# Layer-0 attention/GRU pipeline: moving the layer-norm tail and layer-1 projection of each row tile into the following slot

A Trainium2 kernel in raw Bass, reviewed for correctness before it was run.

## The reference

~~~python
import numpy as np
import jax
import jax.numpy as jnp
def _softmax(x, axis=-1):
    return jax.nn.softmax(x, axis=axis)
def _gelu(x):
    return jax.nn.gelu(x, approximate=True)
def _silu(x):
    return jax.nn.silu(x)
def _sigmoid(x):
    return jax.nn.sigmoid(x)
def _layernorm(x, axis=-1, eps=1e-05):
    m = jnp.mean(x, axis=axis, keepdims=True)
    v = jnp.var(x, axis=axis, keepdims=True)
    return (x - m) / jnp.sqrt(v + eps)
def _scatter_add(tgt, idx, src, axis=0):
    return tgt.at[idx].add(src)
def _segment_sum(src, seg, n):
    return jax.ops.segment_sum(src, seg, n)
kernel_name = 'mk_adj_preln_d2_adj_r2_1492f6'
def setup_inputs(seed: int=0):
    np.random.seed(seed)
    _w = jnp.asarray
    def _rec_inputs():
        import jax
        import jax.numpy as jnp
        _gk = jax.random.key(seed)
        x = -0.0005207 + 1.001 * jax.random.normal(jax.random.fold_in(_gk, 1), (8192, 128), jnp.float32)
        _a = jax.random.bernoulli(jax.random.fold_in(_gk, 2), 0.000244141, (8192, 8192))
        _a = jnp.logical_or(_a, jnp.swapaxes(_a, -1, -2))
        _a = jnp.logical_or(_a, jnp.eye(8192, dtype=bool))
        _af = _a.astype(jnp.float32)
        adj = _af
        return (x, adj)
    x, adj = _rec_inputs()
    def _L0_gnn_setup():
        import jax, jax.numpy as jnp
        import numpy as np
        NEG_INF = -9000000000000000.0
        ALPHA = 0.2
        key = jax.random.key(seed)
        ks = jax.random.split(key, 8)
        N, F = (4096, 128)
        h = jax.random.normal(ks[0], (N, F), dtype=jnp.float32)
        adj = jax.random.randint(ks[1], (N, N), 0, 2).astype(jnp.float32)
        W = jax.random.normal(ks[2], (F, F), dtype=jnp.float32) * 0.05
        a = jax.random.normal(ks[3], (2 * F, 1), dtype=jnp.float32) * 0.05
        w_ih = jax.random.normal(ks[4], (3 * F, F), dtype=jnp.float32) * 0.05
        w_hh = jax.random.normal(ks[5], (3 * F, F), dtype=jnp.float32) * 0.05
        b_ih = jax.random.normal(ks[6], (3 * F,), dtype=jnp.float32) * 0.05
        b_hh = jax.random.normal(ks[7], (3 * F,), dtype=jnp.float32) * 0.05
        return {'h': h, 'adj': adj, 'W': W, 'a': a, 'w_ih': w_ih, 'w_hh': w_hh, 'b_ih': b_ih, 'b_hh': b_hh}
    _L0_gnn_all = _L0_gnn_setup()
    _L0_gnn_in = {k: v for k, v in _L0_gnn_all.items() if k in ('W', 'a', 'w_ih', 'w_hh', 'b_ih', 'b_hh')}
    del _L0_gnn_all
    def _L1_gnn_setup():
        import jax, jax.numpy as jnp
        import numpy as np
        N_NODES = 8192
        D_FEAT = 128
        key = jax.random.key(seed)
        k1, k2, k3 = jax.random.split(key, 3)
        x = jax.random.normal(k1, (N_NODES, D_FEAT), dtype=jnp.float32)
        adj_matrix = jax.random.uniform(k2, (N_NODES, N_NODES), dtype=jnp.float32) / N_NODES
        W = jax.random.normal(k3, (D_FEAT, D_FEAT), dtype=jnp.float32) / np.sqrt(D_FEAT)
        b = jnp.zeros((D_FEAT,), dtype=jnp.float32)
        return {'x': x, 'adj_matrix': adj_matrix, 'W': W, 'b': b}
    _L1_gnn_all = _L1_gnn_setup()
    _L1_gnn_in = {k: v for k, v in _L1_gnn_all.items() if k in ('W', 'b')}
    del _L1_gnn_all
    return {'x': x, 'adj': adj, 'L0_gnn_W': _L0_gnn_in['W'], 'L0_gnn_a': _L0_gnn_in['a'], 'L0_gnn_w_ih': _L0_gnn_in['w_ih'], 'L0_gnn_w_hh': _L0_gnn_in['w_hh'], 'L0_gnn_b_ih': _L0_gnn_in['b_ih'], 'L0_gnn_b_hh': _L0_gnn_in['b_hh'], 'L1_gnn_W': _L1_gnn_in['W'], 'L1_gnn_b': _L1_gnn_in['b']}
def reference(x, adj, L0_gnn_W, L0_gnn_a, L0_gnn_w_ih, L0_gnn_w_hh, L0_gnn_b_ih, L0_gnn_b_hh, L1_gnn_W, L1_gnn_b):
    import jax
    import jax.numpy as jnp
    def _L0_gnn_ref(h, adj, W, a, w_ih, w_hh, b_ih, b_hh):
        import jax, jax.numpy as jnp
        import numpy as np
        NEG_INF = -9000000000000000.0
        ALPHA = 0.2
        F_out = W.shape[1]
        Wh = h @ W
        src = Wh @ a[:F_out]
        dst = Wh @ a[F_out:]
        e = jax.nn.leaky_relu(src + dst.T, ALPHA)
        att = jnp.where(adj > 0, e, NEG_INF)
        att = jax.nn.softmax(att, axis=1)
        h_prime = att @ Wh
        gi = h_prime @ w_ih.T + b_ih
        gh = h @ w_hh.T + b_hh
        i_r, i_z, i_n = jnp.split(gi, 3, axis=1)
        h_r, h_z, h_n = jnp.split(gh, 3, axis=1)
        r = jax.nn.sigmoid(i_r + h_r)
        z = jax.nn.sigmoid(i_z + h_z)
        n = jnp.tanh(i_n + r * h_n)
        return (1.0 - z) * n + z * h
    def _L1_gnn_ref(x, adj_matrix, W, b):
        import jax, jax.numpy as jnp
        import numpy as np
        N_NODES = 8192
        D_FEAT = 128
        h = jnp.einsum('nd,ed->ne', x, W) + b
        return jnp.matmul(adj_matrix, h)
    h = jnp.maximum(_layernorm(x, axis=-1), 0.0)
    x = x + _L0_gnn_ref(h, adj, L0_gnn_W, L0_gnn_a, L0_gnn_w_ih, L0_gnn_w_hh, L0_gnn_b_ih, L0_gnn_b_hh)
    h = jnp.maximum(_layernorm(x, axis=-1), 0.0)
    x = x + _L1_gnn_ref(h, adj, L1_gnn_W, L1_gnn_b)
    return x
_drawn_inputs = setup_inputs
def setup_inputs(seed=0):
    import zlib
    import numpy as np
    out = dict(_drawn_inputs(seed))
    spreads = {'L1_gnn_b': (0.0, 0.1)}
    factors = {'L0_gnn_a': 8.0, 'L0_gnn_b_hh': 4.693}
    for name, (base, spread) in spreads.items():
        noise = np.random.default_rng([zlib.crc32(name.encode()), seed]).standard_normal(out[name].shape)
        drawn = base * np.exp(spread * noise) if base else spread * noise
        out[name] = jnp.asarray(drawn.astype(out[name].dtype))
    for name, factor in factors.items():
        out[name] = (out[name] * factor).astype(out[name].dtype)
    return out
~~~

## The kernel before

This version passed the check below.

~~~python
from contextlib import ExitStack
import concourse.bass as bass
from concourse import mybir
N = 8192
F = 128
P = 128
NT = N // P
CH = 2048
NC = N // CH
GC = 512
NG = N // GC
GPC = CH // GC
NB = 4
LAG = 2
CREDIT = 1
SLOPE = 0.2
NEG = 9000000000000000.0
LEAST = -3.0e38
EPS = 1e-5
f32 = mybir.dt.float32
ALU = mybir.AluOpType
ACT = mybir.ActivationFunctionType
AX = mybir.AxisListType
def general_path(nc, x, adj, w, a, w_ih, w_hh, b_ih, b_hh, w1, b1, out):
    x_t = x.rearrange("(t p) f -> t p f", p=P)
    out_t = out.rearrange("(t p) f -> t p f", p=P)
    adj_t = adj.rearrange("(t p) n -> t p n", p=P)
    ctx = ExitStack()
    with ctx:
        def sb(name, shape, dt=f32):
            return ctx.enter_context(nc.sbuf_tensor("g_" + name, shape, dt))
        def ps(name):
            return ctx.enter_context(nc.psum_tensor("g_" + name, [P, 512], f32))
        def sem(name):
            return ctx.enter_context(nc.semaphore("g_" + name))
        H = sb("H", [P, NT, F])
        WH = sb("WH", [P, NT, F + 2])
        DB = sb("DB", [P, N])
        A = [sb(f"A{b}", [P, CH]) for b in range(2)]
        Z = [sb(f"Z{b}", [P, N]) for b in range(2)]
        PT = [sb(f"PT{b}", [P, GC]) for b in range(NB)]
        ident = sb("ident", [P, P])
        ones = sb("ones", [1, P])
        wext = sb("wext", [P, F + 2])
        wab = sb("wab", [P, P])
        wT = sb("wT", [P, F])
        w1T = sb("w1T", [P, F])
        acol = sb("acol", [P, 2])
        wihT = sb("wihT", [P, 3 * F])
        whhT = sb("whhT", [P, 3 * F])
        raw = Z[0][:, 0:7 * F].rearrange("p (c f) -> p c f", f=F)
        brow = Z[1][0:1, 0:7 * F]
        bsum = Z[1][0:1, 7 * F:9 * F]
        bias = sb("bias", [P, 4 * F])
        b1b = sb("b1b", [P, F])
        epst = sb("epst", [P, 1])
        stat = sb("stat", [P, 6])
        mv = sb("mv", [P, 2])
        std = sb("std", [P, 1])
        rstd = sb("rstd", [P, 1])
        hs = sb("hs", [P, F])
        xt = sb("xt", [P, F])
        hp = sb("hp", [P, F])
        gT = sb("gT", [P, 2 * F])
        gs = sb("gs", [P, 4 * F])
        rz = sb("rz", [P, 2 * F])
        nn = sb("nn", [P, F])
        tmp = sb("tmp", [P, F])
        x1s = sb("x1s", [P, F])
        ve = sb("ve", [P, 1])
        half = sb("half", [P, 1])
        scol = sb("scol", [P, 1])
        mx4 = sb("mx4", [P, NC])
        mx = sb("mx", [P, 1])
        mxs = sb("mxs", [P, 1])
        nm = sb("nm", [P, 1])
        rs = [sb(f"rs{b}", [P, NC]) for b in range(2)]
        rsum = sb("rsum", [P, 1])
        rden = sb("rden", [P, 1])
        x1_dram = nc.dram_tensor("x_after_layer_0", [N, F], f32)
        x1_t = x1_dram.ap().rearrange("(t p) f -> t p f", p=P)
        TP = [ps(f"TP{b}") for b in range(NB)]
        TG = ps("TG")
        GP = ps("GP")
        OP = ps("OP")
        s_in, s_id, s_tr, s_cp, s_v = (sem(n) for n in ("w_in", "w_id", "w_tr", "w_cp", "w_v"))
        with nc.Block() as block:
            @block.sync
            def _(sp):
                sp.dma_start(H[:, :, :], x.rearrange("(t p) f -> p t f", p=P)).then_inc(s_in, 16)
                sp.dma_start(raw[:, 0, :], w).then_inc(s_in, 16)
                sp.dma_start(raw[:, 1:4, :], w_ih.rearrange("(c p) f -> p c f", p=P)).then_inc(s_in, 16)
                sp.dma_start(raw[:, 4:7, :], w_hh.rearrange("(c p) f -> p c f", p=P)).then_inc(s_in, 16)
                sp.dma_start(w1T[:, :], w1).then_inc(s_in, 16)
                for c in range(2):
                    sp.dma_start(acol[:, c:c + 1], a[c * F:(c + 1) * F, :]).then_inc(s_in, 16)
                sp.dma_start(brow[0:1, 0:3 * F], b_ih.rearrange("(o n) -> o n", o=1)).then_inc(s_in, 16)
                sp.dma_start(brow[0:1, 3 * F:6 * F], b_hh.rearrange("(o n) -> o n", o=1)).then_inc(s_in, 16)
                sp.dma_start(brow[0:1, 6 * F:7 * F], b1.rearrange("(o n) -> o n", o=1)).then_inc(s_in, 16)
            @block.gpsimd
            def _(pool):
                nc.gpsimd.memset(ident[:, :], 0.0).then_inc(s_id, 1)
                nc.gpsimd.memset(ones[:, :], 1.0).then_inc(s_id, 1)
                nc.gpsimd.memset(epst[:, :], EPS).then_inc(s_id, 1)
                nc.gpsimd.memset(half[:, :], -0.5).then_inc(s_id, 1)
                pool.wait_ge(s_id, 4)
                nc.gpsimd.affine_select(out=ident[:, :], in_=ident[:, :], compare_op=ALU.not_equal, fill=1.0,
                                        base=0, pattern=[[-1, P]], channel_multiplier=1).then_inc(s_id, 1)
            @block.tensor
            def _(pe):
                pe.wait_ge(s_in, 160)
                pe.wait_ge(s_id, 5)
                for k in range(8):
                    src = raw[:, k, :] if k < 7 else w1T[:, :]
                    bank = (TP[0], TP[1])[k // 4]
                    ins = nc.tensor.transpose(bank[:, (k % 4) * F:(k % 4 + 1) * F], src, ident[:, :])
                ins.then_inc(s_tr, 1)
                pe.wait_ge(s_cp, 4)
                nc.tensor.matmul(TG[:, 0:2], wT[:, :], acol[:, :], start=True, stop=True).then_inc(s_tr, 1)
                pe.wait_ge(s_v, 1)
                nc.tensor.matmul(GP[:, 0:2 * F], ones[:, :], bsum[0:1, :], start=True, stop=True)
                nc.tensor.matmul(GP[:, 2 * F:3 * F], ones[:, :], brow[0:1, 2 * F:3 * F], start=True, stop=True)
                nc.tensor.matmul(GP[:, 3 * F:4 * F], ones[:, :], brow[0:1, 5 * F:6 * F], start=True, stop=True)
                nc.tensor.matmul(OP[:, 0:F], ones[:, :], brow[0:1, 6 * F:7 * F], start=True,
                                 stop=True).then_inc(s_tr, 1)
            @block.vector
            def _(dve):
                dve.wait_ge(s_in, 160)
                nc.vector.tensor_tensor(bsum[0:1, :], brow[0:1, 0:2 * F], brow[0:1, 3 * F:5 * F], ALU.add).then_inc(s_v, 1)
                dve.wait_ge(s_tr, 1)
                nc.vector.tensor_copy(wT[:, :], TP[0][:, 0:F]).then_inc(s_cp, 1)
                nc.vector.tensor_copy(wihT[:, :], TP[0][:, F:4 * F]).then_inc(s_cp, 1)
                nc.vector.tensor_copy(whhT[:, :], TP[1][:, 0:3 * F]).then_inc(s_cp, 1)
                nc.vector.tensor_copy(w1T[:, :], TP[1][:, 3 * F:4 * F]).then_inc(s_cp, 1)
                nc.vector.tensor_copy(wext[:, 0:F], raw[:, 0, :]).then_inc(s_v, 1)
                dve.wait_ge(s_tr, 2)
                nc.vector.tensor_copy(wext[:, F:F + 2], TG[:, 0:2]).then_inc(s_v, 1)
                nc.vector.tensor_copy(wab[:, :], TG[:, 1:2].to_broadcast([P, P])).then_inc(s_v, 1)
                dve.wait_ge(s_tr, 3)
                nc.vector.tensor_copy(bias[:, :], GP[:, :]).then_inc(s_v, 1)
                nc.vector.tensor_copy(b1b[:, :], OP[:, 0:F]).then_inc(s_v, 1)
        n_dve, n_std, n_hs, n_tr, n_hT, n_mm, n_wh = (
            sem(n) for n in ("n_dve", "n_std", "n_hs", "n_tr", "n_hT", "n_mm", "n_wh"))
        with nc.Block() as block:
            @block.vector
            def _(dve):
                dve.sem_inc(n_wh, CREDIT)
                with dve.Fori(0, NT) as t:
                    nc.vector.bn_stats(stat[:, :], H[:, t, :]).then_inc(n_dve, 1)
                    dve.drain()
                    nc.vector.bn_aggr(mv[:, :], stat[:, :]).then_inc(n_dve, 1)
                    dve.wait_ge(n_std, t + 1)
                    nc.vector.reciprocal(rstd[:, :], std[:, :]).then_inc(n_dve, 1)
                    dve.wait_ge(n_dve, t * 4 + 3)
                    dve.wait_ge(n_tr, CREDIT + t)
                    nc.vector.tensor_scalar(hs[:, :], H[:, t, :], mv[:, 0:1], rstd[:, :], ALU.subtract,
                                            ALU.mult).then_inc(n_dve, 1)
                    dve.wait_ge(n_dve, t * 4 + 4)
                    nc.vector.tensor_scalar(hs[:, :], hs[:, :], 0.0, None, ALU.max).then_inc(n_hs, 1)
                    dve.wait_ge(n_hs, t + 1)
                    nc.vector.tensor_scalar(H[:, t, :], hs[:, :], 1.0, None, ALU.mult)
                    dve.wait_ge(n_mm, CREDIT + t + 1)
                    nc.vector.tensor_scalar(WH[:, t, :], GP[:, 0:F + 2], 1.0, None, ALU.mult)
                    nc.vector.tensor_copy(DB[:, bass.ts(t, P)], GP[:, 2 * F:3 * F]).then_inc(n_wh, 1)
            @block.scalar
            def _(act):
                act.sem_inc(n_hT, CREDIT)
                with act.Fori(0, NT) as t:
                    act.wait_ge(n_dve, t * 4 + 2)
                    nc.scalar.activation(std[:, :], mv[:, 1:2], ACT.Sqrt, bias=epst[:, :]).then_inc(n_std, 1)
                    act.wait_ge(n_tr, CREDIT + t + 1)
                    act.wait_ge(n_mm, CREDIT + t)
                    nc.scalar.activation(gT[:, 0:F], TG[:, 0:F], ACT.Copy).then_inc(n_hT, 1)
            @block.tensor
            def _(pe):
                pe.sem_inc(n_tr, CREDIT)
                pe.sem_inc(n_mm, CREDIT)
                with pe.Fori(0, NT) as t:
                    pe.wait_ge(n_hs, t + 1)
                    pe.wait_ge(n_hT, CREDIT + t)
                    nc.tensor.transpose(TG[:, 0:F], hs[:, :], ident[:, :]).then_inc(n_tr, 1)
                    pe.wait_ge(n_hT, CREDIT + t + 1)
                    pe.wait_ge(n_wh, CREDIT + t)
                    nc.tensor.matmul(GP[:, 0:F + 2], gT[:, 0:F], wext[:, :], start=True, stop=True)
                    nc.tensor.matmul(GP[:, 2 * F:3 * F], wab[:, :], gT[:, 0:F], start=True,
                                     stop=True).then_inc(n_mm, 1)
        a_in = [sem(f"a_in{b}") for b in range(2)]
        a_v = [sem(f"a_v{b}") for b in range(2)]
        a_max = sem("a_max")
        a_ms = sem("a_ms")
        a_x = sem("a_x")
        a_l = sem("a_l")
        a_p = sem("a_p")
        a_tr = sem("a_tr")
        a_pt = sem("a_pt")
        a_mm = sem("a_mm")
        g_v, g_a, g_p, g_r = sem("g_v"), sem("g_a"), sem("g_p"), sem("g_r")
        x_in, x_out = sem("x_in"), sem("x_out")
        KM, KV, KA, KP = 3, 18, 4, 4
        def wait(eng, s, value):
            if not isinstance(value, int) or value > 0:
                eng.wait_ge(s, value)
        def slots(eng, slot, first, last):
            for T in range(first, 3):
                slot(T, T % 2)
            with eng.Fori(0, (NT - 4) // 2) as k:
                for d in range(3, 5):
                    slot(k * 2 + d, d % 2)
            for T in range(NT - 1, last + 1):
                slot(T, T % 2)
        with nc.Block() as block:
            @block.sync
            def _(sp):
                def slot(T, u, static=True):
                    if not (isinstance(T, int) and T >= NT):
                        for c in range(NC):
                            wait(sp, a_v[c % 2], T * 2 + c // 2)
                            sp.dma_start(A[c % 2][:, :], adj_t[T, :, c * CH:(c + 1) * CH]).then_inc(a_in[c % 2], 16)
                    if isinstance(T, int) and T < 2:
                        if T == 0:
                            sp.dma_start(xt[:, :], x_t[0, :, :]).then_inc(x_in, 16)
                        return
                    sp.wait_ge(g_v, (T - 2) * KV + 12)
                    sp.dma_start(x1_t[T - 2, :, :], x1s[:, :]).then_inc(x_out, 16)
                    if not (isinstance(T, int) and T > NT):
                        sp.dma_start(xt[:, :], x_t[T - 1, :, :]).then_inc(x_in, 16)
                slots(sp, slot, 0, NT + 1)
                sp.wait_ge(x_out, NT * 16)
            @block.vector
            def _(dve):
                def mask(e, u, c):
                    b = c % 2
                    if c == 0:
                        wait(dve, a_tr, (e - 1) * NG)
                        nc.vector.tensor_scalar(scol[:, :], WH[:, e, F:F + 1], 1.0, None, ALU.mult)
                    dve.wait_ge(a_in[b], (e * 2 + c // 2 + 1) * 16)
                    nc.vector.tensor_scalar(A[b][:, :], A[b][:, :], 0.0, -NEG, ALU.is_le, ALU.mult)
                    dve.drain()
                    nc.vector.tensor_tensor_reduce(out=Z[u][:, c * CH:(c + 1) * CH], in0=A[b][:, :],
                                                   in1=DB[:, c * CH:(c + 1) * CH], scale=1.0, scalar=LEAST,
                                                   op0=ALU.add, op1=ALU.max,
                                                   accum_out=mx4[:, c:c + 1]).then_inc(a_v[b], 1)
                def maximum(e, u):
                    wait(dve, a_v[1], (e + 1) * 2)
                    nc.vector.tensor_reduce(mx[:, :], mx4[:, :], AX.X, ALU.max).then_inc(a_max, 1)
                def shift(e):
                    dve.wait_ge(a_ms, e + 1)
                    nc.vector.scalar_tensor_tensor(nm[:, :], mxs[:, :], SLOPE, mxs[:, :], ALU.mult,
                                                   ALU.max).then_inc(a_max, 1)
                    dve.wait_ge(a_max, e * KM + 2)
                    nc.vector.tensor_scalar(nm[:, :], nm[:, :], -1.0, None, ALU.mult).then_inc(a_max, 1)
                def leaky(e, u, c):
                    dve.wait_ge(a_x, e * NC + c + 1)
                    z = Z[u][:, c * CH:(c + 1) * CH]
                    nc.vector.scalar_tensor_tensor(z, z, SLOPE, z, ALU.mult, ALU.max).then_inc(a_l, 1)
                def gru(g, part):
                    def after(n):
                        dve.wait_ge(g_v, g * KV + n)
                    def done(ins):
                        ins.then_inc(g_v, 1)
                    if part == 0:
                        dve.wait_ge(a_p, (g + 1) * NC)
                        done(nc.vector.tensor_reduce(rsum[:, :], rs[g_par[0]][:, :], AX.X, ALU.add))
                        after(1)
                        done(nc.vector.reciprocal(rden[:, :], rsum[:, :]))
                        nc.vector.tensor_scalar(hs[:, :], H[:, g, :], 1.0, None, ALU.mult)
                        after(2)
                        dve.wait_ge(a_mm, (g + 1) * NG)
                        done(nc.vector.tensor_scalar(hp[:, :], OP[:, 0:F], rden[:, :], None, ALU.mult))
                    elif part == 1:
                        dve.wait_ge(g_p, g * KP + 2)
                        done(nc.vector.tensor_tensor(gs[:, :], GP[:, :], bias[:, :], ALU.add))
                    elif part == 2:
                        dve.wait_ge(g_a, g * KA + 2)
                        done(nc.vector.tensor_scalar(rz[:, :], rz[:, :], 0.5, 0.5, ALU.mult, ALU.add))
                        after(5)
                        done(nc.vector.tensor_tensor(tmp[:, :], rz[:, 0:F], gs[:, 3 * F:4 * F], ALU.mult))
                        after(6)
                        done(nc.vector.tensor_tensor(tmp[:, :], tmp[:, :], gs[:, 2 * F:3 * F], ALU.add))
                    elif part == 3:
                        dve.wait_ge(g_a, g * KA + 3)
                        done(nc.vector.tensor_tensor(tmp[:, :], hs[:, :], nn[:, :], ALU.subtract))
                        after(8)
                        done(nc.vector.tensor_tensor(tmp[:, :], tmp[:, :], rz[:, F:2 * F], ALU.mult))
                        after(9)
                        done(nc.vector.tensor_tensor(tmp[:, :], tmp[:, :], nn[:, :], ALU.add))
                        after(10)
                        done(nc.vector.tensor_scalar(tmp[:, :], tmp[:, :], 1.0, None, ALU.mult))
                        after(11)
                        dve.wait_ge(x_in, (g + 1) * 16)
                        wait(dve, x_out, g * 16)
                        done(nc.vector.tensor_tensor(x1s[:, :], tmp[:, :], xt[:, :], ALU.add))
                        after(12)
                        done(nc.vector.bn_stats(stat[:, :], x1s[:, :]))
                        dve.drain()
                        done(nc.vector.bn_aggr(mv[:, :], stat[:, :]))
                        after(14)
                        done(nc.vector.tensor_scalar(ve[:, :], mv[:, 1:2], EPS, None, ALU.add))
                    elif part == 4:
                        dve.wait_ge(g_r, g + 1)
                        done(nc.vector.tensor_scalar(hp[:, :], x1s[:, :], mv[:, 0:1], rstd[:, :], ALU.subtract,
                                                     ALU.mult))
                        after(16)
                        done(nc.vector.tensor_scalar(hp[:, :], hp[:, :], 0.0, None, ALU.max))
                    else:
                        dve.wait_ge(g_p, g * KP + 4)
                        done(nc.vector.tensor_tensor(H[:, g, :], GP[:, 0:F], b1b[:, :], ALU.add))
                g_par = [0]
                ORDER = ["v0", "g0", "v1", "v2", "g1", "v3", "max", "g2", "shift", "l0", "g3", "l1", "g4", "l2",
                         "l3", "g5"]
                def slot(T, u):
                    has_g = not (isinstance(T, int) and T < 1)
                    has_e = not (isinstance(T, int) and T > NT - 2)
                    g_par[0] = 1 - u
                    for what in ORDER:
                        if what[0] == "g":
                            if has_g:
                                gru(T - 1, int(what[1]))
                        elif has_e:
                            if what[0] == "v":
                                mask(T + 1, 1 - u, int(what[1]))
                            elif what[0] == "l":
                                leaky(T + 1, 1 - u, int(what[1]))
                            elif what == "max":
                                maximum(T + 1, 1 - u)
                            else:
                                shift(T + 1)
                for T in range(-1, 0):
                    slot(T, 1)
                slots(dve, slot, 0, NT)
            @block.gpsimd
            def _(pool):
                def step(g):
                    pool.wait_ge(g_v, g * KV + 15)
                    nc.gpsimd.tensor_tensor(rstd[:, :], ve[:, :], half[:, :], ALU.pow).then_inc(g_r, 1)
                with pool.Fori(0, NT) as g:
                    step(g)
            @block.scalar
            def _(act):
                def add(e, u, c):
                    act.wait_ge(a_v[c % 2], e * 2 + c // 2 + 1)
                    z = Z[u][:, c * CH:(c + 1) * CH]
                    nc.scalar.activation(z, z, ACT.Identity, bias=scol[:, :]).then_inc(a_x, 1)
                def add_max(e):
                    act.wait_ge(a_max, e * KM + 1)
                    nc.scalar.activation(mxs[:, :], mx[:, :], ACT.Identity, bias=scol[:, :]).then_inc(a_ms, 1)
                def exp(e, u, c):
                    act.wait_ge(a_l, e * NC + c + 1)
                    if c == 0:
                        act.wait_ge(a_max, (e + 1) * KM)
                    z = Z[u][:, c * CH:(c + 1) * CH]
                    nc.scalar.activation(z, z, ACT.Exp, bias=nm[:, :], accum_out=rs[u][:, c:c + 1]).then_inc(a_p, 1)
                def copy(T, c):
                    act.wait_ge(a_tr, T * NG + c + 1)
                    wait(act, a_mm, T * NG + c + 1 - NB)
                    nc.scalar.activation(PT[c % NB][:, :], TP[c % NB][:, :], ACT.Copy).then_inc(a_pt, 1)
                def gru(g, part):
                    if part == 0:
                        act.wait_ge(g_p, g * KP + 1)
                        nc.scalar.activation(gT[:, :], TG[:, 0:2 * F], ACT.Copy).then_inc(g_a, 1)
                    elif part == 1:
                        act.wait_ge(g_v, g * KV + 4)
                        nc.scalar.activation(rz[:, :], gs[:, 0:2 * F], ACT.Tanh, scale=0.5).then_inc(g_a, 1)
                    elif part == 2:
                        act.wait_ge(g_v, g * KV + 7)
                        nc.scalar.activation(nn[:, :], tmp[:, :], ACT.Tanh).then_inc(g_a, 1)
                    else:
                        act.wait_ge(g_p, g * KP + 3)
                        nc.scalar.activation(gT[:, 0:F], TG[:, 0:F], ACT.Copy).then_inc(g_a, 1)
                PLAN = {2: ["g0"], 3: ["x0"], 5: ["x1"], 6: ["g1"], 7: ["x2"], 9: ["x3", "m"], 10: ["g2"],
                        11: ["e0"], 12: ["e1"], 13: ["g3"], 14: ["e2"], 15: ["e3"]}
                def slot(T, u):
                    has_t = not (isinstance(T, int) and (T < 0 or T > NT - 1))
                    has_g = not (isinstance(T, int) and T < 1)
                    has_e = not (isinstance(T, int) and T > NT - 2)
                    for c in range(NG):
                        if has_t:
                            copy(T, c)
                        for what in PLAN.get(c, []):
                            if what[0] == "g" and has_g:
                                gru(T - 1, int(what[1]))
                            elif what == "m" and has_e:
                                add_max(T + 1)
                            elif what[0] == "x" and has_e:
                                add(T + 1, 1 - u, int(what[1]))
                            elif what[0] == "e" and has_e:
                                exp(T + 1, 1 - u, int(what[1]))
                slot(-1, 1)
                slots(act, slot, 0, NT)
            @block.tensor
            def _(pe):
                def transposes(T, u, c):
                    if c % GPC == 0:
                        pe.wait_ge(a_p, T * NC + c // GPC + 1)
                    wait(pe, a_pt, T * NG + c + 1 - NB)
                    for k in range(4):
                        j = 4 * c + k
                        ins = nc.tensor.transpose(TP[c % NB][:, k * P:(k + 1) * P], Z[u][:, j * P:(j + 1) * P],
                                                  ident[:, :])
                    ins.then_inc(a_tr, 1)
                def product(T, c):
                    if c == 0:
                        wait(pe, g_v, (T - 1) * KV + 3)
                    pe.wait_ge(a_pt, T * NG + c + 1)
                    for k in range(4):
                        j = 4 * c + k
                        ins = nc.tensor.matmul(OP[:, 0:F], PT[c % NB][:, k * P:(k + 1) * P], WH[:, j, 0:F],
                                               start=(j == 0), stop=(j == NT - 1))
                    ins.then_inc(a_mm, 1)
                def gru(g, part):
                    if part == 0:
                        pe.wait_ge(g_v, g * KV + 3)
                        nc.tensor.transpose(TG[:, 0:F], hp[:, :], ident[:, :])
                        nc.tensor.transpose(TG[:, F:2 * F], hs[:, :], ident[:, :]).then_inc(g_p, 1)
                    elif part == 1:
                        pe.wait_ge(g_a, g * KA + 1)
                        nc.tensor.matmul(GP[:, 0:3 * F], gT[:, 0:F], wihT[:, :], start=True, stop=False)
                        nc.tensor.matmul(GP[:, 0:2 * F], gT[:, F:2 * F], whhT[:, 0:2 * F], start=False, stop=False)
                        nc.tensor.matmul(GP[:, 3 * F:4 * F], gT[:, F:2 * F], whhT[:, 2 * F:3 * F], start=False,
                                         stop=True).then_inc(g_p, 1)
                    elif part == 2:
                        pe.wait_ge(g_v, g * KV + 17)
                        nc.tensor.transpose(TG[:, 0:F], hp[:, :], ident[:, :]).then_inc(g_p, 1)
                    else:
                        pe.wait_ge(g_a, g * KA + 4)
                        nc.tensor.matmul(GP[:, 0:F], gT[:, 0:F], w1T[:, :], start=True, stop=True).then_inc(g_p, 1)
                PLAN = {2: 0, 4: 1, 13: 2, 15: 3}
                def slot(T, u):
                    has_t = not (isinstance(T, int) and T > NT - 1)
                    has_g = not (isinstance(T, int) and T < 1)
                    for c in range(NG):
                        if has_t:
                            transposes(T, u, c)
                            if c >= LAG:
                                product(T, c - LAG)
                        if c in PLAN and has_g:
                            gru(T - 1, PLAN[c])
                    if has_t:
                        for c in range(NG - LAG, NG):
                            product(T, c)
                slots(pe, slot, 0, NT)
        l_in, l_x = [sem(f"l_in{b}") for b in range(2)], [sem(f"l_x{b}") for b in range(2)]
        l_tr, l_pt, l_mm, l_o = sem("l_tr"), sem("l_pt"), sem("l_mm"), sem("l_o")
        l_out = [sem(f"l_out{b}") for b in range(2)]
        OB = [OP, GP]
        xin = [gs[:, 0:F], gs[:, F:2 * F]]
        ot = [gs[:, 2 * F:3 * F], gs[:, 3 * F:4 * F]]
        with nc.Block() as block:
            def pairs(eng, slot):
                for T in range(2):
                    slot(T, T, 0)
                with eng.Fori(1, NT // 2) as k:
                    for d in range(2):
                        slot(k * 2 + d, d, k)
            @block.sync
            def _(sp):
                def slot(T, u, n):
                    wait(sp, l_tr, (T - 1) * NG)
                    sp.dma_start(Z[u][:, :], adj_t[T, :, :], max_dma_last_dim=8192).then_inc(l_in[u], 16)
                    wait(sp, l_o, T - 1)
                    sp.dma_start(xin[u], x1_t[T, :, :]).then_inc(l_x[u], 16)
                pairs(sp, slot)
            @block.tensor
            def _(pe):
                def slot(T, u, n):
                    def product(c):
                        pe.wait_ge(l_pt, T * NG + c + 1)
                        if c == 0:
                            wait(pe, l_o, T - 1)
                        for k in range(4):
                            j = 4 * c + k
                            ins = nc.tensor.matmul(OB[u][:, 0:F], PT[c % NB][:, k * P:(k + 1) * P], H[:, j, :],
                                                   start=(j == 0), stop=(j == NT - 1))
                        ins.then_inc(l_mm, 1)
                    for c in range(NG):
                        if c == 0:
                            pe.wait_ge(l_in[u], (n + 1) * 16)
                        wait(pe, l_pt, T * NG + c + 1 - NB)
                        for k in range(4):
                            j = 4 * c + k
                            ins = nc.tensor.transpose(TP[c % NB][:, k * P:(k + 1) * P], Z[u][:, j * P:(j + 1) * P],
                                                      ident[:, :])
                        ins.then_inc(l_tr, 1)
                        if c >= LAG:
                            product(c - LAG)
                    for c in range(NG - LAG, NG):
                        product(c)
                pairs(pe, slot)
            def copies(eng, half, write):
                def slot(T, u, n):
                    for c in range(NG):
                        eng.wait_ge(l_tr, T * NG + c + 1)
                        wait(eng, l_mm, T * NG + c + 1 - NB)
                        write(PT[c % NB][:, :], TP[c % NB][:, :]).then_inc(l_pt, 1)
                return slot
            @block.scalar
            def _(act):
                pairs(act, copies(act, 0, lambda o, i: nc.scalar.activation(o, i, ACT.Copy)))
            @block.vector
            def _(dve):
                def slot(T, u, n):
                    dve.wait_ge(l_mm, (T + 1) * NG)
                    dve.wait_ge(l_x[u], (n + 1) * 16)
                    wait(dve, l_out[u], n * 16)
                    nc.vector.tensor_tensor(ot[u], OB[u][:, 0:F], xin[u], ALU.add).then_inc(l_o, 1)
                pairs(dve, slot)
            @block.gpsimd
            def _(pool):
                def slot(T, u, n):
                    pool.wait_ge(l_o, T + 1)
                    pool.wait_ge(s_id, 1)
                    pool.dma_start(out_t[T, :, :], ot[u]).then_inc(l_out[u], 16)
                pairs(pool, slot)
                for b in range(2):
                    pool.wait_ge(l_out[b], NT // 2 * 16)
_INS = ['x', 'adj', 'L0_gnn_W', 'L0_gnn_a', 'L0_gnn_w_ih', 'L0_gnn_w_hh', 'L0_gnn_b_ih', 'L0_gnn_b_hh',
        'L1_gnn_W', 'L1_gnn_b']
_OUTS = [((8192, 128), 'float32')]
def kernel(**inputs):
    import numpy as _np
    import concourse.bacc as _bacc
    from concourse import mybir as _mybir
    from concourse.bass_utils import run_bass_kernel_spmd as _run
    nc = _bacc.Bacc("TRN2", target_bir_lowering=False, num_devices=1)
    arrays, args = {}, []
    for name in _INS:
        arr = _np.ascontiguousarray(inputs[name])
        arrays[f"in_{name}_dram"] = arr
        args.append(nc.dram_tensor(f"in_{name}_dram", arr.shape, _mybir.dt.from_np(arr.dtype),
                                   kind="ExternalInput").ap())
    for i, (shape, dtype) in enumerate(_OUTS):
        dt = _mybir.dt.from_np(_np.dtype(dtype))
        args.append(nc.dram_tensor(f"out_{i}_dram", shape, dt, kind="ExternalOutput").ap())
    general_path(nc, *args)
    r = _run(nc, [arrays], core_ids=[0])
    return r.results[0]["out_0_dram"]
~~~

## The change

The change shortens the GRU chain that each slot of the layer-0 pipeline must finish. The last steps for a row tile (transpose of the normalised `hp`, its copy to `gT`, the product with `w1T`, the biased write into `H`) move to the start of the next slot, as work for `T - 2`. DVE gets a "late" step before `g0`, ACT a "late" entry at group 1, and PE entries at groups 0 and 2. The remaining GRU parts are spread anew around the exponentials and leaky steps, and DVE, ACT and PE each run one extra slot, to `NT + 1`, to drain the last tile.

~~~diff
--- before.py
+++ after.py
@@ -305,16 +305,19 @@
                     else:
                         dve.wait_ge(g_p, g * KP + 4)
                         done(nc.vector.tensor_tensor(H[:, g, :], GP[:, 0:F], b1b[:, :], ALU.add))
                 g_par = [0]
-                ORDER = ["v0", "g0", "v1", "v2", "g1", "v3", "max", "g2", "shift", "l0", "g3", "l1", "g4", "l2",
-                         "l3", "g5"]
+                ORDER = ["v0", "late", "g0", "v1", "v2", "g1", "v3", "max", "g2", "shift", "l0", "l1", "l2", "l3",
+                         "g3", "g4"]
                 def slot(T, u):
-                    has_g = not (isinstance(T, int) and T < 1)
+                    has_g = not (isinstance(T, int) and (T < 1 or T > NT))
                     has_e = not (isinstance(T, int) and T > NT - 2)
                     g_par[0] = 1 - u
                     for what in ORDER:
-                        if what[0] == "g":
+                        if what == "late":
+                            if not (isinstance(T, int) and T < 2):
+                                gru(T - 2, 5)
+                        elif what[0] == "g":
                             if has_g:
                                 gru(T - 1, int(what[1]))
                         elif has_e:
                             if what[0] == "v":
@@ -326,9 +329,9 @@
                             else:
                                 shift(T + 1)
                 for T in range(-1, 0):
                     slot(T, 1)
-                slots(dve, slot, 0, NT)
+                slots(dve, slot, 0, NT + 1)
             @block.gpsimd
             def _(pool):
                 def step(g):
                     pool.wait_ge(g_v, g * KV + 15)
@@ -366,28 +369,31 @@
                         nc.scalar.activation(nn[:, :], tmp[:, :], ACT.Tanh).then_inc(g_a, 1)
                     else:
                         act.wait_ge(g_p, g * KP + 3)
                         nc.scalar.activation(gT[:, 0:F], TG[:, 0:F], ACT.Copy).then_inc(g_a, 1)
-                PLAN = {2: ["g0"], 3: ["x0"], 5: ["x1"], 6: ["g1"], 7: ["x2"], 9: ["x3", "m"], 10: ["g2"],
-                        11: ["e0"], 12: ["e1"], 13: ["g3"], 14: ["e2"], 15: ["e3"]}
+                PLAN = {1: ["late"], 3: ["x0"], 4: ["g0"], 5: ["x1"], 7: ["g1"], 8: ["x2"], 9: ["m", "x3"], 10: ["g2"],
+                        12: ["e0"], 13: ["e1"], 15: ["e2", "e3"]}
                 def slot(T, u):
                     has_t = not (isinstance(T, int) and (T < 0 or T > NT - 1))
-                    has_g = not (isinstance(T, int) and T < 1)
+                    has_g = not (isinstance(T, int) and (T < 1 or T > NT))
                     has_e = not (isinstance(T, int) and T > NT - 2)
                     for c in range(NG):
                         if has_t:
                             copy(T, c)
                         for what in PLAN.get(c, []):
-                            if what[0] == "g" and has_g:
+                            if what == "late":
+                                if not (isinstance(T, int) and T < 2):
+                                    gru(T - 2, 3)
+                            elif what[0] == "g" and has_g:
                                 gru(T - 1, int(what[1]))
                             elif what == "m" and has_e:
                                 add_max(T + 1)
                             elif what[0] == "x" and has_e:
                                 add(T + 1, 1 - u, int(what[1]))
                             elif what[0] == "e" and has_e:
                                 exp(T + 1, 1 - u, int(what[1]))
                 slot(-1, 1)
-                slots(act, slot, 0, NT)
+                slots(act, slot, 0, NT + 1)
             @block.tensor
             def _(pe):
                 def transposes(T, u, c):
                     if c % GPC == 0:
@@ -423,23 +429,24 @@
                         nc.tensor.transpose(TG[:, 0:F], hp[:, :], ident[:, :]).then_inc(g_p, 1)
                     else:
                         pe.wait_ge(g_a, g * KA + 4)
                         nc.tensor.matmul(GP[:, 0:F], gT[:, 0:F], w1T[:, :], start=True, stop=True).then_inc(g_p, 1)
-                PLAN = {2: 0, 4: 1, 13: 2, 15: 3}
+                PLAN = {0: (2, 2), 2: (2, 3), 3: (1, 0), 5: (1, 1)}
                 def slot(T, u):
                     has_t = not (isinstance(T, int) and T > NT - 1)
-                    has_g = not (isinstance(T, int) and T < 1)
                     for c in range(NG):
                         if has_t:
                             transposes(T, u, c)
                             if c >= LAG:
                                 product(T, c - LAG)
-                        if c in PLAN and has_g:
-                            gru(T - 1, PLAN[c])
+                        if c in PLAN:
+                            back, part = PLAN[c]
+                            if not isinstance(T, int) or 0 <= T - back < NT:
+                                gru(T - back, part)
                     if has_t:
                         for c in range(NG - LAG, NG):
                             product(T, c)
-                slots(pe, slot, 0, NT)
+                slots(pe, slot, 0, NT + 1)
         l_in, l_x = [sem(f"l_in{b}") for b in range(2)], [sem(f"l_x{b}") for b in range(2)]
         l_tr, l_pt, l_mm, l_o = sem("l_tr"), sem("l_pt"), sem("l_mm"), sem("l_o")
         l_out = [sem(f"l_out{b}") for b in range(2)]
         OB = [OP, GP]
~~~

## The check

The check is the build for the chip, then a run in the instruction-level simulator with its race detector on. The run must end, and the outputs must be finite and agree with the reference within bounds. The ways it can end:

A. it passes
B. a data race: two accesses to the same memory (SBUF, PSUM or DRAM) that nothing orders, a PSUM bank conflict among them
C. a semaphore race: a wait that different increments can meet, or an increment or clear that is not ordered with a wait and can change what the wait sees
D. deadlock or hang: instructions wait on each other for ever, whether the build finds the cycle, the simulator stops, or the run times out
E. NaN or inf turns up in an output or on the way
F. wrong values: finite, but they differ from the reference by more than the check allows
G. a read of memory that was never written or still holds another tile's data, or an access out of bounds
H. the build refuses the kernel: no space, an operand or instruction that the hardware rules do not allow, or a check of the builder such as low-precision accumulation
I. the chip stops the program with an error

## The review, before the run

**Semaphore counts.** Per tile, `g_v` still gets 18 increments, `g_a` 4 and `g_p` 4.
- DVE issues the 18th for `T-2` (late) before the first for `T-1`.
- ACT issues part 3 of `T-2` at c=1, before part 0 of `T-1` at c=4.
- PE issues parts 2 and 3 of `T-2` at c=0 and c=2, before parts 0 and 1 of `T-1` at c=3 and c=5.

Order within each semaphore is kept. The extra slot `NT + 1` gives every tile its tail: `0 <= T - back < NT` on PE, `T > NT` guards on DVE and ACT.

**Buffers carried across the slot edge.**
- `hp`: PE part 2 reads it in the next slot. `g0` overwrites it only after late part 5, which waits `g_p >= g*KP + 4`. Safe.
- `TG`: PE part 0 of the next tile follows PE part 3, which waited `g_a >= g*KA + 4`, so ACT's read is over. Safe.
- `gT`: ACT `g0` waits for a `g_p` value that lies beyond part 3 of the previous tile. Safe.
- `GP`: PE part 0 waits `g_v >= g*KV + 3`, past the previous tile's 18. Part 1 therefore cannot overwrite what part 5 reads. Safe.
- `x1s`, `xt`, `rstd`, `ve`: parts 3 and 4 stay in the same slot, with the same `x_in`, `x_out` and `g_r` waits. Safe.
- `nm`, `scol`, `rs`: the `a_ms`, `a_x` and `a_l` chains still order them with `l0`–`l3` moved ahead of `g3`. Safe.
- Shapes, dtypes and arithmetic are unchanged. PSUM still uses seven whole-bank tensors.

**Cross-engine waits: the place that deserves the least trust.** PE work inside one group runs as `transposes(T, u, c)`, then `product(T, c - LAG)` for c >= 2, then the `PLAN` entry. At c=2 that means `product(T, 0)` comes before `gru(T - 2, 3)`. `product` with c == 0 protects `OP` with `wait(pe, g_v, (T - 1) * KV + 3)`. It needs DVE's `g0` for `T-1` to have read `OP` into `hp`.

DVE's order is now `"v0", "late", "g0"`. The late step is `gru(T - 2, 5)`, which begins with `dve.wait_ge(g_p, g * KP + 4)`. The fourth `g_p` increment of that tile comes only from PE's `gru(T - 2, 3)`, which sits behind `product(T, 0)`.

With numbers:
- Slot 1 has no late step. DVE runs `g0` for tile 0 (`g_v` = 3), PE passes `product(1, 0)`, and PE parts 0 and 1 bring `g_p` to 2. DVE ends the slot at `g_v` = 17.
- Slot 2 on PE, c=0: part 2 of tile 0 sees `g_v >= 17`, so `g_p` = 3. At c=1 ACT copies `TG` and `g_a` reaches 4.
- Slot 2 on PE, c=2: `product(2, 0)` waits for `g_v >= 1*18 + 3 = 21`.
- Slot 2 on DVE: after `v0`, late waits for `g_p >= 0*4 + 4 = 4`. `g_v` stands at 17. The increments 18 to 21 all lie behind this wait.

PE cannot reach part 3 without `g_v` 21, and DVE cannot reach 21 without part 3. No other engine increments either semaphore. PE's stream is in order, so the later matmul cannot pass the wait.

The old code had no such cycle: part 5 of `T-1` ran at the end of slot T and PE part 3 at c=15, both long after `g0` had released `product(T, 0)`.

T = 2 is one of the statically emitted slots (`range(first, 3)`), so the stop comes before the `Fori` is entered. Slots 0 and 1 trace through without a block, and no race was found before slot 2. Nothing in the build should object, since each instruction is the same as before.

Chances: A 2%, B 2%, C 1%, D 93%, E 0.5%, F 0.5%, G 0.5%, H 0.5%, I 0%.

Forecast: D

## The result

The version deadlocked.

~~~text
DeadlockException: Deadlock detected!
simulate(): machine quiescent with 10 timeline(s) still parked — deadlock:
  core 0 I-1168: parked on SemWait { wait: SyncWait { sync_type: semaphore, id: 121, ant_name: Some("g_a_tr"), wait_mode: sem_ge_imm, wait_value: Some(36), wait_reg: None }, receive_overhead_ns: 4 }
  core 0 I-1969: parked on SemWait { wait: SyncWait { sync_type: semaphore, id: 124, ant_name: Some("g_g_v"), wait_mode: sem_ge_imm, wait_value: Some(21), wait_reg: None }, receive_overhead_ns: 12 }
  core 0 I-3997: parked on SemWait { wait: SyncWait { sync_type: semaphore, id: 115, ant_name: Some("g_a_v1"), wait_mode: sem_ge_reg, wait_value: None, wait_reg: Some("SP_tmp_283") }, receive_overhead_ns: 0 }
  core 0 I-516: parked on SemWait { wait: SyncWait { sync_type: semaphore, id: 126, ant_name: Some("g_g_p"), wait_mode: sem_ge_imm, wait_value: Some(4), wait_reg: None }, receive_overhead_ns: 7 }
  core 0 I-518: parked on DeviceAcquire { device: Engine { engine: DVE, component: WAIT_STAGE }, role: OTHER, parts: DeviceParts { mask: 65535, mode: 0 } }
  core 0 I-520: parked on DeviceAcquire { device: Engine { engine: DVE, component: WAIT_STAGE }, role: OTHER, parts: DeviceParts { mask: 65535, mode: 0 } }
  core 0 I-521: parked on DeviceAcquire { device: Engine { engine: DVE, component: WAIT_STAGE }, role: OTHER, parts: DeviceParts { mask: 65535, mode: 0 } }
  core 0 I-523: parked on DeviceAcquire { device: Engine { engine: DVE, component: WAIT_STAGE }, role: OTHER, parts: DeviceParts { mask: 65535, mode: 0 } }
  core 0 I-996: parked on SemWait { wait: SyncWait { sync_type: semaphore, id: 124, ant_name: Some("g_g_v"), wait_mode: sem_ge_reg, wait_value: None, wait_reg: Some("Pool_tmp_993") }, receive_overhead_ns: 35 }
  core 0 I-997: parked on DeviceAcquire { device: Engine { engine: Pool, component: WAIT_STAGE }, role: OTHER, parts: DeviceParts { mask: 65535, mode: 0 } }
  Core 0: DVE waits for PE, PE waits for DVE.
  The program has branches, so an instruction said to be still to come may never run.
  Core 0: DVE is stuck at I-516 (TensorTensor, kernel.py:307): g_g_p (Sem126) is 3 and must be >= 4. PE I-1975 (Matmult, kernel.py:432) would add 1, but comes 5 instructions after I-1969, where PE is stuck; 20 more instructions would add to it.
  Core 0: PE is stuck at I-1969 (EventSemaphore, just before kernel.py:413): g_g_v (Sem124) is 17 and must be >= 21. DVE I-516 (TensorTensor, kernel.py:307) would add 1, but DVE is stuck at it; 90 more instructions would add to it.
[cut]
~~~

## The repair

A later version passed the same check. Against the failing version:

~~~diff
--- before.py
+++ after.py
@@ -370,7 +370,7 @@
                     else:
                         act.wait_ge(g_p, g * KP + 3)
                         nc.scalar.activation(gT[:, 0:F], TG[:, 0:F], ACT.Copy).then_inc(g_a, 1)
-                PLAN = {1: ["late"], 3: ["x0"], 4: ["g0"], 5: ["x1"], 7: ["g1"], 8: ["x2"], 9: ["m", "x3"], 10: ["g2"],
+                PLAN = {0: ["late"], 3: ["x0"], 4: ["g0"], 5: ["x1"], 7: ["g1"], 8: ["x2"], 9: ["m", "x3"], 10: ["g2"],
                         12: ["e0"], 13: ["e1"], 15: ["e2", "e3"]}
                 def slot(T, u):
                     has_t = not (isinstance(T, int) and (T < 0 or T > NT - 1))
@@ -430,7 +430,7 @@
                     else:
                         pe.wait_ge(g_a, g * KA + 4)
                         nc.tensor.matmul(GP[:, 0:F], gT[:, 0:F], w1T[:, :], start=True, stop=True).then_inc(g_p, 1)
-                PLAN = {0: (2, 2), 2: (2, 3), 3: (1, 0), 5: (1, 1)}
+                PLAN = {0: (2, 2), 1: (2, 3), 3: (1, 0), 5: (1, 1)}
                 def slot(T, u):
                     has_t = not (isinstance(T, int) and T > NT - 1)
                     for c in range(NG):
~~~

## Which parts matter

Each of these was run through the same check:

- only the part of the repair at lines 373 to 373 (from `PLAN = {1: ["late"], 3: ["x0"], 4: ["g0"], 5: ["x1"], 7: ["g1"], 8: ["`) of the failing version: deadlocked, as before
- only the part of the repair at lines 433 to 433 (from `PLAN = {0: (2, 2), 2: (2, 3), 3: (1, 0), 5: (1, 1)}`) of the failing version: passed the check

## Why

**The fault.** PE's plan put the last GRU part of the older tile behind a product that needs DVE to move on, while DVE now waits for that last part first. The lines are `PLAN = {0: (2, 2), 2: (2, 3), 3: (1, 0), 5: (1, 1)}` on PE and `ORDER = ["v0", "late", "g0", ...` on DVE.

**Code order on PE, group 2.** The body runs `transposes(T, u, c)`, then `product(T, c - LAG)` because `LAG = 2`, and only then the `PLAN` entry. So `product(T, 0)` precedes `gru(T - 2, 3)`. The product opens with `wait(pe, g_v, (T - 1) * KV + 3)`, which keeps `OP` from being restarted before DVE has read it. Part 3 carries the fourth `g_p` increment of tile `T - 2`.

**Code order on DVE.** `late` is `gru(T - 2, 5)` and begins with `dve.wait_ge(g_p, g * KP + 4)`. `g0`, which supplies the third `g_v` increment of tile `T - 1`, comes after it.

**The first slot with a late step is T = 2.**
- DVE has finished parts 0 to 4 of tile 0, so `g_v` is 17. Its late step needs `g_p` >= 0 * 4 + 4 = 4.
- PE has run parts 0, 1 and 2 of tile 0, so `g_p` is 3. `product(2, 0)` needs `g_v` >= 1 * 18 + 3 = 21.
- Increments 18 to 21 of `g_v` lie on DVE from the late step on. Increment 4 of `g_p` lies on PE behind the product.

The tool shows exactly these values. DVE is at I-516, line 307, the write into `H`: "g_g_p (Sem126) is 3 and must be >= 4". PE is at I-1969, before line 413: "g_g_v (Sem124) is 17 and must be >= 21". Counting back from the matmul at line 432, line 413 is the matmul in `product`. The missing increment is that line 432 matmul, 5 instructions further on PE.

**The others only follow.** The wait for `g_a_tr` >= 36 is 2 * 16 + 3 + 1, that is `copy(2, 3)` on ACT, whose transposes lie behind PE's stop. ACT had therefore passed its late copy at group 1.

**The repair.** The run of parts decides: the PE line alone passed, and the ACT line alone deadlocked as before.

With `1: (2, 3)`, part 3 comes after `transposes(T, u, 1)` and before the first product at c = 2. Its own wait, `g_a >= g * KA + 4`, is met by ACT's late copy. Even at ACT group 1, that copy stands behind `copy(T, 1)` and waits for the `g_p` increment of part 2, and PE has already issued the work that both need. PE then raises `g_p` to 4, DVE runs late and `g0`, and `product(T, 0)` is released. No wait is dropped, and the guard on `OP` stands, so this is a cure.

The ACT change from group 1 to group 0 has nothing to do with the fault. It issues the `gT` copy earlier; what that does to the run time is not shown.

**Not settled.** The tool output is cut, and the register waits on the sync and Pool queues do not show their values. By the code, every slot from T = 2 to NT - 1 has the same order, but the run stopped at the first.

## On a chip

The same program should hang on a chip. The Trainium skill's "TensorE: Matmul & The Clock Gate" says that matmuls start and finish in program order and that only weight loads are pulled ahead, and its "Debugging Trainium Hangs" lists an unsatisfiable set of semaphore waits as a cause of kernel hangs. No chip run is shown.

## The review in hindsight

The review was right in letter and cause. The deciding step was to write out the order inside one PE group, "`transposes(T, u, c)`, then `product(T, c - LAG)` for c >= 2, then the `PLAN` entry". It then placed DVE's `late` before `g0` and counted both semaphores for slot 2. Its values, `g_v` at 17 against 21 and `g_p` at 3 against 4, are those of the tool.

One sentence is to be read of the engines in the cycle, not of every queue: "so the stop comes before the `Fori` is entered". That holds for PE, DVE and ACT, whose parked waits on 21, 4 and 36 are immediates. The sync and Pool queues were parked on register values, so they were already in their loops. Pool's `step` is emitted only inside its `Fori`, which the code shows. The forecast does not depend on it.

The places it called safe, such as `hp`, `TG`, `gT` and `GP`, keep their waits in the version that passed.

## What to carry to other kernels

When a step is moved across the edge of a software-pipelined slot, write each engine's new order in one list and mark what every wait needs and who supplies it. An in-order engine must not place a needed increment behind a wait that depends on that increment. Look also at work that a helper issues implicitly in the same group, here a lagged product ahead of the plan entry. Count the first slot in which the moved step exists, because consistent totals per tile do not exclude a cycle.
